# A change to a kernel

A Trainium2 kernel in raw Bass. Each change is traced through the code before it is run; then its result is given, and at the end why.

## The inputs

From the reference program:

~~~python
kernel_name = 'mk_gnn_preln_d1_gnn_r64_9ec9bb'
~~~

The reference program's inputs, by name, type and shape:

~~~text
x: float32 [10000, 512]
src: int32 [5000]
dst: int32 [5000]
L0_gnn_Wp0: float32 [512, 512]
L0_gnn_bp0: float32 [512]
L0_gnn_Wl0: float32 [512, 512]
L0_gnn_bl0: float32 [512]
L0_gnn_Wr0: float32 [512, 512]
L0_gnn_g0: float32 [512]
L0_gnn_be0: float32 [512]
L0_gnn_Wp1: float32 [512, 512]
L0_gnn_bp1: float32 [512]
L0_gnn_Wl1: float32 [512, 512]
L0_gnn_bl1: float32 [512]
L0_gnn_Wr1: float32 [512, 512]
L0_gnn_g1: float32 [512]
L0_gnn_be1: float32 [512]
L0_gnn_Wp2: float32 [512, 512]
L0_gnn_bp2: float32 [512]
L0_gnn_Wl2: float32 [512, 512]
L0_gnn_bl2: float32 [512]
L0_gnn_Wr2: float32 [512, 512]
~~~

## The kernel

This version passes the check below. Parts that the changes do not touch are left out, as marked.

~~~python
from contextlib import ExitStack
import concourse.bass as bass
from concourse import mybir
P = 128
ALU = mybir.AluOpType
ACT = mybir.ActivationFunctionType
F32 = mybir.dt.float32
F32R = mybir.dt.float32r
BF16 = mybir.dt.bfloat16
I32 = mybir.dt.int32
# ... lines 11 to 23 stand in the diff
AHEAD_RELU = 9
AHEAD_STATS = 8
# ... lines 26 to 35 left out
STEP_SHIFT_COLS = 8
STEP_SPLIT_R = 12
# ... lines 38 to 47 stand in the diff
    K = D // P
    NODE_TILES = -(-N // P)
    LAST_ROWS = N - (NODE_TILES - 1) * P
    GROUPS = EDGE_TILES // GROUP
    GROUP_ROWS = GROUP * EDGE_ROWS
    PAD_NODE = NODE_TILES * P
    TABLE_ROWS = PAD_NODE + P
    assert D == 512 and EDGE_TILES % GROUP == 0 and EDGE_ROWS <= P and PAD_NODE < P * P
    assert GROUP_ROWS % 2 == 0 and XT_RING * K * P <= K * GROUP_ROWS
    assert out.shape[0] == TABLE_ROWS
    with ExitStack() as ctx:
        def sb(name, shape, dt):
            return ctx.enter_context(nc.sbuf_tensor(name, shape, dt))
        def sem(name):
            return ctx.enter_context(nc.semaphore(name))
# ... lines 63 to 66 left out
        dst_table = nc.dram_tensor("dst_table", [EDGE_TILES, EDGE_ROWS], F32).ap()
        bank = [ctx.enter_context(nc.psum_tensor(f"bank{i}", [P, 512], F32)) for i in range(8)]
        stage = sb("stage", [P, K, D], F32)
        w_high = {m: sb(f"w_high_{m}", [P, K, D], F32R) for m in "plr"}
        w_low = {m: sb(f"w_low_{m}", [P, K, D], F32R) for m in "plr"}
        bias_z = sb("bias_z", [P, D], F32)
        bias_z_stage = sb("bias_z_stage", [P, D], F32)
        bias_p = sb("bias_p", [P, K], F32)
        bias_p_stage = sb("bias_p_stage", [P, K], F32)
        gain = sb("gain", [P, K], F32)
        shift = sb("shift", [P, K], F32)
# ... lines 78 to 124 stand in the diff
        rstd = sb("rstd", [P, IN_RING], F32)
        off = sb("off", [P, IN_RING], F32)
        consts = sem("consts")
        ones_done = sem("ones_done")
        pads_done = sem("pads_done")
# ... lines 130 to 132 left out
        rows_loaded = sem("rows_loaded")
        rows_float = sem("rows_float")
        rows_stored = sem("rows_stored")
        digits = sem("digits")
# ... lines 137 to 152 stand in the diff
        high_done = {m: sem(f"high_done_{m}") for m in "plr"}
        low_done = {m: sem(f"low_done_{m}") for m in "plr"}
# ... lines 155 to 181 left out
        e_xt_high = sem("e_xt_high")
# ... lines 183 to 195 stand in the diff
            return t // ring + 1
# ... lines 197 to 221 left out
        def _(sp):
# ... lines 223 to 229 left out
            def load_node(l, t):
                slot = t % IN_RING
                rows = LAST_ROWS if l == 0 and t == NODE_TILES - 1 else P
                if t >= IN_RING:
                    sp.wait_ge(n_xn, l * NODE_TILES + t - IN_RING + 1)
                source = x_in if l == 0 else node_z
                sp.dma_start(rows_in[0:rows, slot, :], source[t * P:t * P + rows, :]).then_inc(n_loaded[slot], DMA)
            def load_rows(c):
                tiles = EDGE_TILES // ROW_CHUNKS
                sp.wait_ge(rows_stored, DMA)
                sp.dma_start(dst_row[:, c * tiles:(c + 1) * tiles, :].rearrange("p t e -> p (t e)"),
                             dst_table[c * tiles:(c + 1) * tiles, :].rearrange("(a t) e -> a (t e)", a=1)
                             .to_broadcast([P, tiles * EDGE_ROWS])).then_inc(row_loaded[c], DMA)
            load_node(0, 0)
# ... lines 244 to 253 stand in the diff
            for t in range(4, IN_RING):
                load_node(0, t)
            sp.wait_ge(spare_cleared, 1)
            sp.dma_start(node_z[PAD_NODE:TABLE_ROWS, :], rows_out[:, 0, :]).then_inc(n_stored[0], DMA)
            sp.dma_start(out[PAD_NODE:TABLE_ROWS, :], rows_out[:, 0, :]).then_inc(n_stored[0], DMA)
            for l in range(LAYERS):
                target = node_z if l + 1 < LAYERS else out
                if l:
                    sp.wait_ge(e_added, DMA * EDGE_TILES * l)
# ... lines 263 to 267 left out
                for i in NODE_STEPS:
# ... lines 269 to 275 left out
                    if l == LAYERS - 1 and is_node(t):
                        slot = t % RES_RING
                        rows = LAST_ROWS if t == NODE_TILES - 1 else P
                        if t >= RES_RING:
                            sp.wait_ge(n_out, l * NODE_TILES + t - RES_RING + 1)
                        sp.dma_start(residual[0:rows, slot, :], x_in[t * P:t * P + rows, :]
                                     ).then_inc(res_loaded[slot], DMA)
                    t = i + AHEAD_XN
                    if is_node(t):
                        slot = t % XN_RING
                        sp.wait_ge(n_xn, l * NODE_TILES + t + 1)
                        sp.dma_start(node_x[t * P:(t + 1) * P, :], xn[:, slot, :]).then_inc(n_xn_stored[slot], DMA)
                    t = i + AHEAD_XN + IN_RING
                    if t >= IN_RING and is_node(t):
# ... lines 290 to 296 stand in the diff
                        sp.wait_ge(low_done["r"], K)
                        load_b("p", 0)
                    if i == STEP_LOAD_L:
                        sp.wait_ge(low_done["p"], K * (l + 1))
                        if l:
                            sp.wait_ge(shift_p_product, l)
                        load_b("l", l)
                if l + 1 < LAYERS:
                    sp.wait_ge(low_done["l"], K * (l + 1))
                    sp.wait_ge(e_product, l * EDGE_TILES + STEP_LOAD_R)
# ... lines 307 to 317 left out
            for s in range(1, OUT_RING):
                sp.wait_ge(n_stored[s], DMA * LAYERS * uses(NODE_TILES, OUT_RING, s))
            sp.wait_ge(e_added, DMA * EDGE_TILES * LAYERS)
        @block.gpsimd
        def _(pool):
            G = nc.gpsimd
            def triangle(buf, compare, sign=1):
                G.affine_select(out=buf[:], in_=ones[:], compare_op=compare, fill=0.0, base=0,
                                pattern=[[sign, P]], channel_multiplier=-sign).then_inc(consts, 1)
            G.memset(eps[:], EPS).then_inc(consts, 1)
# ... lines 328 to 345 stand in the diff
                pool.wait_ge(high_done["l"], K * l + k + 1)
                G.tensor_tensor(w_low["l"][:, k, :], stage[:, k, :], w_high["l"][:, k, :].bitcast(F32),
                                ALU.subtract).then_inc(low_done["l"], 1)
            def gather(l, t):
                slot = t % IN_RING
                if t >= IN_RING:
# ... lines 352 to 358 stand in the diff
                slot = t % OUT_RING
                pool.wait_ge(e_out, e + 1)
                if e:
                    pool.wait_ge(e_added, DMA * e)
                G.indirect_dma_start(
                    out=node_z if l + 1 < LAYERS else out,
                    out_offset=bass.IndirectOffsetOnAxis(ap=into_i[:, t:t + 1], axis=0),
# ... lines 366 to 389 stand in the diff
                        split_l(l, k)
                if l == LAYERS - 1:
                    pool.wait_ge(bias_z_done, l)
                    for t in range(NODE_TILES):
                        slot = t % RES_RING
                        pool.wait_ge(res_loaded[slot], DMA * turns(t, RES_RING))
                        G.tensor_tensor(residual[:, slot, :], residual[:, slot, :], bias_z[:], ALU.add
# ... lines 397 to 402 stand in the diff
                if l == 0:
                    pool.wait_ge(into_ready, 1)
# ... lines 405 to 416 left out
        def _(pe):
# ... lines 418 to 427 left out
            def node_product(l, t):
# ... lines 429 to 433 left out
                for k in range(K):
                    if t == 0:
                        pe.wait_ge(low_done["r"], K * l + k + 1)
                    psum = bank[4 + t % 4][:]
                    nc.tensor.matmul(psum, low[:, k, :], w_high["r"][:, k, :], start=(k == 0), stop=False)
                    nc.tensor.matmul(psum, high[:, k, :], w_low["r"][:, k, :], start=False, stop=False)
                    last = nc.tensor.matmul(psum, high[:, k, :], w_high["r"][:, k, :],
                                            start=False, stop=(k == K - 1))
                last.then_inc(n_product, 1)
            def count(t):
# ... lines 444 to 462 stand in the diff
                for m in range(K):
                    for k in range(K):
                        last = nc.tensor.matmul(bank[2][:, m:m + 1], stage[:, k, m * P:(m + 1) * P],
                                                shift[:, k:k + 1], start=(k == 0), stop=(k == K - 1))
                last.then_inc(shift_p_product, 1)
            def shift_z(l):
                pe.wait_ge(shift_cols_done, l)
                pe.wait_ge(e_h_pre, EDGE_TILES * l)
                for k in range(K):
                    pe.wait_ge(r_loaded[k], DMA * (l + 1))
                    last = nc.tensor.matmul(bank[3][:], shift_cols[:, k, :], stage[:, k, :],
# ... lines 474 to 486 left out
            def project(l, g, m):
# ... lines 488 to 496 left out
                for k in range(K):
                    nc.tensor.matmul(psum, w_high["p"][:, k, cols], low[:, k, :], start=(k == 0), stop=False)
                    nc.tensor.matmul(psum, w_high["p"][:, k, cols], high[:, k, :], start=False, stop=False)
                    last = nc.tensor.matmul(psum, w_low["p"][:, k, cols], high[:, k, :],
                                            start=False, stop=(k == K - 1))
                last.then_inc(e_projected, 1)
            def edge_product(l, t):
                e = l * EDGE_TILES + t
                g, i = t // GROUP, t % GROUP
                if i == 0:
                    pe.wait_ge(e_h_low, l * EDGE_TILES + (g + 1) * GROUP)
# ... lines 508 to 532 stand in the diff
                        node_turn(l, i + AHEAD_TURN)
                    if is_node(i):
# ... lines 535 to 542 stand in the diff
                    if l and i == STEP_SHIFT_P:
# ... lines 544 to 546 left out
                for t in range(EDGE_TURNS_AT, GROUP):
                    edge_turn(l, t)
                for m in range(GROUP):
                    project(l, 0, m)
                    edge_turn(l, GROUP + m)
                for s in range(EDGE_TILES):
                    g, i = s // GROUP, s % GROUP
                    if s + 2 * GROUP < EDGE_TILES:
                        edge_turn(l, s + 2 * GROUP)
# ... lines 556 to 564 stand in the diff
        def _(act):
            S = nc.scalar
            act.wait_ge(consts, CONSTS)
            def high_r(l, k):
# ... lines 569 to 572 left out
                S.activation(w_high["r"][:, k, :], stage[:, k, :], ACT.Identity,
                             scale=gain[:, k:k + 1] if l else 1.0).then_inc(high_done["r"], 1)
# ... lines 575 to 596 left out
            def node_norm(l, t):
# ... lines 598 to 603 left out
                S.activation(xn[:, to, :], rows_in[:, slot, :], ACT.Identity, bias=off[:, slot:slot + 1],
                             scale=rstd[:, slot:slot + 1]).then_inc(n_xn, 1)
            def edge_xt_high(l, t):
                e, g = l * EDGE_TILES + t, t // GROUP
                act.wait_ge(e_turned, e + 1)
                if t == GROUP:
                    act.wait_ge(n_product, NODE_TILES * (l + 1))
                if g >= 2 and t % GROUP == 0:
                    act.wait_ge(e_projected, l * EDGE_TILES + (g - 1) * GROUP)
                S.activation(edge_xt(xt_high, t),
# ... lines 614 to 633 stand in the diff
                    act.wait_ge(e_added, DMA * (e - OUT_RING + 1))
# ... lines 635 to 641 stand in the diff
                    if is_node(i + AHEAD_STD):
# ... lines 643 to 647 left out
                    if is_node(i + AHEAD_XN):
# ... lines 649 to 654 stand in the diff
                        high_l(l, i - STEP_SPLIT_L)
                    if 0 <= i - (NODE_TILES - EDGE_TURNS_AT) < EDGE_TURNS_AT:
                        edge_xt_high(l, i - (NODE_TILES - EDGE_TURNS_AT))
                for t in range(EDGE_TURNS_AT, GROUP):
                    edge_xt_high(l, t)
                for m in range(GROUP):
                    h_high_of(l, 0, m)
# ... lines 662 to 674 stand in the diff
        @block.vector
        def _(dve):
            V = nc.vector
            dve.wait_ge(consts, CONSTS)
            def low_of(m, l, k):
                dve.wait_ge(high_done[m], K * l + k + 1)
                V.scalar_tensor_tensor(out=w_low[m][:, k, :], in0=stage[:, k, :],
# ... lines 682 to 713 left out
            def node_out(l, t):
# ... lines 715 to 722 left out
                if l == LAYERS - 1:
                    dve.wait_ge(res_done, t + 1)
                    V.tensor_tensor(rows_out[:, slot, :], bank[4 + t % 4][:], residual[:, t % RES_RING, :], ALU.add
# ... lines 726 to 769 stand in the diff
                dve.wait_ge(affine_loaded, 2 * DMA * l)
                for k in range(K):
                    last = V.tensor_scalar(shift_cols[:, k, :], ones[:], shift[:, k:k + 1], None, ALU.mult)
                last.then_inc(shift_cols_done, 1)
            def bias_p_of(l):
                dve.wait_ge(bias_p_loaded, DMA * (l + 1))
                if l:
                    dve.wait_ge(shift_p_product, l)
                    V.tensor_tensor(bias_p[:], bank[2][:, 0:K], bias_p_stage[:], ALU.add).then_inc(bias_p_done, 1)
# ... lines 779 to 784 left out
            def edge_xt_low(l, t):
# ... lines 786 to 788 left out
                if l == 0:
                    last = V.scalar_tensor_tensor(out=low, in0=turned, scalar=0.0, in1=high,
                                                  op0=ALU.max, op1=ALU.subtract)
                else:
                    last = V.tensor_tensor(low, turned, high, ALU.subtract)
                last.then_inc(e_xt_low, 1)
            def h_pre_of(l, g, m):
                h = l * EDGE_TILES + g * GROUP + m
                dve.wait_ge(e_projected, h + 1)
                if l == 0 and g == 0 and m == 0:
# ... lines 799 to 819 stand in the diff
                for i in NODE_STEPS:
# ... lines 821 to 831 left out
                        node_off(l, i + AHEAD_STD)
# ... lines 833 to 848 stand in the diff
                    if 0 <= i - STEP_SPLIT_P < K:
# ... lines 850 to 852 left out
                    if l == 0 and i == STEP_SHARE:
                        dve.wait_ge(count_read, EDGE_TILES)
                        V.reciprocal(share[0:EDGE_ROWS, :], edge_count[0:EDGE_ROWS, :]).then_inc(share_done, 1)
                    if 0 <= i - (NODE_TILES - EDGE_TURNS_AT) < EDGE_TURNS_AT:
                        edge_xt_low(l, i - (NODE_TILES - EDGE_TURNS_AT))
                for t in range(EDGE_TURNS_AT, GROUP):
# ... lines 859 to 864 stand in the diff
                    g, i = s // GROUP, s % GROUP
                    if s + 2 * GROUP < EDGE_TILES:
# ... lines 867 to 876 stand in the diff
                        low_of("r", l + 1, s - STEP_SPLIT_R)
def kernel(**inputs):
# ... lines 879 to 883 left out
    def given(name, a):
        a = np.ascontiguousarray(a)
        arrays[name] = a
        return nc.dram_tensor(name, a.shape, mybir.dt.from_np(a.dtype), kind="ExternalInput").ap()
# ... lines 888 to 891 left out
    rows = edges // tiles
# ... lines 893 to 895 left out
    dst_rows = given("dst_rows", np.asarray(inputs["dst"]).reshape(tiles, rows))
# ... lines 897 to 913 left out
~~~

## The check

Each version is built for the chip and then run in the instruction-level simulator with its race detector on. The run must end, and the outputs must be finite and agree with the reference within bounds. A version can fail by a data race, a semaphore race, a deadlock, NaN or inf, wrong values, a read of memory that it has not written, or a refusal by the build. The simulator fills memory that was never written with NaN and refuses most reads of bytes that still belong to an earlier tile.

## Change 1, to the kernel above

~~~diff
--- before.py
+++ after.py
@@ -11,13 +11,15 @@
 EPS = 1e-5
 LAYERS = 3
 DMA = 16
-CONSTS = 7
+CONSTS = 8
 IN_RING = 8
 XN_RING = 4
 XT_RING = 3
 OUT_RING = 4
 RES_RING = 4
 HOT_RING = 4
+SORT_RING = 4
+PLACE_RING = 3
 STEP_RING = 4
 ROW_CHUNKS = 4
 GROUP = 4
@@ -38,10 +40,11 @@
 STEP_ROWS_FLOAT = -5
 STEP_LOAD_ROWS = -1
 STEP_RANK = 2
-STEP_PLACES = 43
-STEP_LOOKUP = 46
+STEP_SORT = 4
+STEP_SORTED = 45
+STEP_LOOKUP = 48
 LOOKUPS = 2
-STEP_SHARE = 70
+STEP_SHARE = 71
 def sage_kernel(nc, x_in, src_cols, dst_cols, dst_rows, weights, out):
     N, D = x_in.shape
     EDGE_TILES, EDGE_ROWS = dst_rows.shape
@@ -78,47 +81,64 @@
         shift_cols = sb("shift_cols", [P, K, P], F32)
         ones = sb("ones", [P, P], F32)
         ident = sb("ident", [P, P], F32)
-        below = sb("below", [P, P], F32)
+        after = sb("after", [P, P], F32)
         column_no = sb("column_no", [P, P], F32)
         spare_row = sb("spare_row", [P, 1], F32)
         first_node = sb("first_node", [P, 1], F32)
+        partition_no = sb("partition_no", [P, 1], F32)
         step_down = sb("step_down", [P, P], F32)
         eps = sb("eps", [P, 1], F32)
         dst_i = sb("dst_i", [P, EDGE_TILES], I32)
         src_i = sb("src_i", [P, EDGE_TILES], I32)
+        part_i = sb("part_i", [P, 4, EDGE_TILES], I32)
         hi_i = sb("hi_i", [P, EDGE_TILES], I32)
-        lo_i = sb("lo_i", [P, EDGE_TILES], I32)
-        into_i = sb("into_i", [P, EDGE_TILES], I32)
         dst_f = sb("dst_f", [P, EDGE_TILES], F32)
         hi_f = sb("hi_f", [P, EDGE_TILES], F32)
         lo_f = sb("lo_f", [P, EDGE_TILES], F32)
-        earlier = sb("earlier", [P, EDGE_TILES], F32)
+        key_f = sb("key_f", [P, EDGE_TILES], F32)
+        place = sb("place", [P, EDGE_TILES], F32)
+        number = sb("number", [P, 2, EDGE_TILES], F32)
+        values = sb("values", [P, EDGE_TILES, 4], BF16)
+        in_order = sb("in_order", [P, EDGE_TILES, 4], F32)
+        sorted_src_f = sb("sorted_src_f", [P, EDGE_TILES], F32)
+        sorted_src = sb("sorted_src", [P, EDGE_TILES], I32)
+        sorted_number = sb("sorted_number", [P, EDGE_TILES], F32)
+        sorted_lo = sb("sorted_lo", [P, EDGE_TILES], F32)
+        continues = sb("continues", [P, EDGE_TILES], F32)
         to_spare = sb("to_spare", [P, EDGE_TILES], F32)
         moved = sb("moved", [P, EDGE_TILES], F32)
         into_f = sb("into_f", [P, EDGE_TILES], F32)
+        into_i = sb("into_i", [P, EDGE_TILES], I32)
         edge_count = sb("edge_count", [P, EDGE_TILES], F32)
         share = sb("share", [P, EDGE_TILES], F32)
-        rows_i = sb("rows_i", [EDGE_TILES, EDGE_ROWS], I32)
-        rows_f = sb("rows_f", [EDGE_TILES, EDGE_ROWS], F32)
         hot = shift_cols[:].rearrange("p k c -> p (k c)").bitcast(BF16).rearrange(
             "p (r a c) -> p r a c", r=HOT_RING, a=2)
-        counts = sb("counts", [P, P], F32)
-        count_steps = sb("count_steps", [P, P], F32)
-        reached = sb("reached", [P, STEP_RING, EDGE_ROWS], F32)
         unused = sb("unused", [P, LOOKUPS, P], BF16)
         dst_row = sb("dst_row", [P, EDGE_TILES, EDGE_ROWS], F32)
-        same = sb("same", [P, 2, P], F32R)
+        carry = sb("carry", [P, EDGE_TILES, EDGE_ROWS], BF16)
         rows_in = sb("rows_in", [P, IN_RING, D], F32)
         xn = sb("xn", [P, XN_RING, D], F32)
         residual = sb("residual", [P, RES_RING, D], F32)
         rows_out = sb("rows_out", [P, OUT_RING, D], F32)
+        spare = [residual[:, i // 4, (i % 4) * P:(i % 4 + 1) * P] for i in range(9)]
+        rows_i = spare[0][0:EDGE_TILES, 0:EDGE_ROWS].bitcast(I32)
+        rows_f = spare[1][0:EDGE_TILES, 0:EDGE_ROWS]
+        row_keys = spare[2][0:EDGE_TILES, 0:EDGE_ROWS]
+        counts, count_steps, steps_lo_f = spare[3:6]
+        steps_i = [spare[i].bitcast(I32) for i in (6, 7)]
+        steps_b = spare[8].bitcast(BF16).rearrange("p (a c) -> p a c", a=2)
         xt_high = [sb(f"xt_high{i}", [P, K * GROUP_ROWS], F32R) for i in range(2)]
         xt_low = [sb(f"xt_low{i}", [P, K * GROUP_ROWS], F32R) for i in range(2)]
         h_pre = sb("h_pre", [P, 2, GROUP_ROWS], F32)
+        early = h_pre[:].rearrange("p a c -> p (a c)").bitcast(BF16)
+        nb_words, perm_words, reach_words = PLACE_RING * 2 * P, SORT_RING * EDGE_ROWS, STEP_RING * EDGE_ROWS
+        assert nb_words + perm_words + reach_words <= 4 * GROUP_ROWS
+        number_b = early[:, 0:nb_words].rearrange("p (r a c) -> p r a c", r=PLACE_RING, a=2)
+        perm = early[:, nb_words:nb_words + perm_words].rearrange("p (r c) -> p r c", r=SORT_RING)
+        reached = early[:, nb_words + perm_words:nb_words + perm_words + reach_words].rearrange(
+            "p (r c) -> p r c", r=STEP_RING)
         h_high = sb("h_high", [P, 2, K, GROUP_ROWS], F32R)
         h_low = sb("h_low", [P, 2, K, GROUP_ROWS], F32R)
-        p_high = sb("p_high", [P, 2, D], F32R)
-        p_low = sb("p_low", [P, 2, D], F32R)
         stats = sb("stats", [P, IN_RING, 6], F32)
         mean = sb("mean", [P, IN_RING, 2], F32)
         std = sb("std", [P, IN_RING], F32)
@@ -137,16 +157,26 @@
         hot_done = sem("hot_done")
         counted = sem("counted")
         counts_copied = sem("counts_copied")
+        steps_made = sem("steps_made")
         steps_product = sem("steps_product")
         steps_copied = sem("steps_copied")
         reached_done = sem("reached_done")
         looked_up = sem("looked_up")
-        steps_made = sem("steps_made")
         count_read = sem("count_read")
         share_done = sem("share_done")
         row_loaded = sems("row_loaded", ROW_CHUNKS)
-        row_ranked = sem("row_ranked")
-        into_steps = sem("into_steps")
+        keys_done = sem("keys_done")
+        values_done = sem("values_done")
+        placed = sem("placed")
+        perm_done = sem("perm_done")
+        number_b_done = sem("number_b_done")
+        tile_sorted = sem("tile_sorted")
+        row_sorted = sem("row_sorted")
+        carry_done = sem("carry_done")
+        order_steps = sem("order_steps")
+        number_done = sem("number_done")
+        next_product = sem("next_product")
+        src_ready = sem("src_ready")
         into_ready = sem("into_ready")
         r_loaded = sems("r_loaded", K)
         b_loaded = sem("b_loaded")
@@ -183,13 +213,10 @@
         e_xt_low = sem("e_xt_low")
         e_projected = sem("e_projected")
         e_h_pre = sem("e_h_pre")
+        e_h_sum = sem("e_h_sum")
         e_h_high = sem("e_h_high")
         e_h_low = sem("e_h_low")
         e_product = sem("e_product")
-        e_p_high = sem("e_p_high")
-        e_p_low = sem("e_p_low")
-        e_same = sem("e_same")
-        e_summed = sem("e_summed")
         e_out = sem("e_out")
         e_added = sem("e_added")
         def turns(t, ring):
@@ -244,10 +271,10 @@
             load_r(0)
             for t in range(1, 4):
                 load_node(0, t)
-            sp.wait_ge(pads_done, 3)
+            sp.wait_ge(pads_done, 2)
             sp.dma_start(dst_i[0:EDGE_ROWS, :], dst_cols).then_inc(graph_loaded, DMA)
             sp.dma_start(src_i[0:EDGE_ROWS, :], src_cols).then_inc(graph_loaded, DMA)
-            sp.dma_start(rows_i[:], dst_rows).then_inc(rows_loaded, DMA)
+            sp.dma_start(rows_i, dst_rows).then_inc(rows_loaded, DMA)
             sp.dma_start(bias_z[:], weights[0]["bl"].rearrange("(a n) -> a n", a=1).to_broadcast([P, D])
                          ).then_inc(bias_z_loaded, DMA)
             sp.dma_start(bias_p_stage[:], weights[0]["bp"]).then_inc(bias_p_loaded, DMA)
@@ -290,7 +317,7 @@
                         load_node(l, t)
                     if l == 0 and i == STEP_ROWS_FLOAT:
                         sp.wait_ge(rows_float, 1)
-                        sp.dma_start(dst_table, rows_f[:]).then_inc(rows_stored, DMA)
+                        sp.dma_start(dst_table, row_keys).then_inc(rows_stored, DMA)
                     if l == 0 and 0 <= i - STEP_LOAD_ROWS < ROW_CHUNKS:
                         load_rows(i - STEP_LOAD_ROWS)
                     if l == 0 and i == 1:
@@ -328,18 +355,23 @@
             G.memset(ones[:], 1.0).then_inc(ones_done, 1)
             pool.wait_ge(ones_done, 1)
             triangle(ident, ALU.is_equal)
-            triangle(below, ALU.is_gt, -1)
             G.memset(dst_i[:], PAD_NODE).then_inc(pads_done, 1)
             G.memset(src_i[:], 0).then_inc(pads_done, 1)
-            G.memset(earlier[:], 1.0).then_inc(pads_done, 1)
+            G.memset(continues[:], 1.0).then_inc(pads_done, 1)
+            G.memset(in_order[:], 0.0).then_inc(pads_done, 1)
+            G.memset(carry[:], 0.0).then_inc(pads_done, 1)
             G.iota(column_no[:], pattern=[[1, P]], base=0, channel_multiplier=0,
                    allow_small_or_imprecise_dtypes=True).then_inc(consts, 1)
             G.iota(spare_row[:], pattern=[[1, 1]], base=PAD_NODE, channel_multiplier=1,
                    allow_small_or_imprecise_dtypes=True).then_inc(consts, 1)
-            G.iota(first_node[:], pattern=[[1, 1]], base=0, channel_multiplier=P,
+            G.iota(partition_no[:], pattern=[[1, 1]], base=0, channel_multiplier=1,
+                   allow_small_or_imprecise_dtypes=True).then_inc(consts, 1)
+            G.iota(first_node[:], pattern=[[1, 1]], base=1, channel_multiplier=P,
                    allow_small_or_imprecise_dtypes=True).then_inc(consts, 1)
             G.affine_select(out=step_down[:], in_=ones[:], compare_op=ALU.is_equal, fill=0.0, base=-1,
                             pattern=[[1, P]], channel_multiplier=-1).then_inc(next_done, 1)
+            G.affine_select(out=after[:], in_=ones[:], compare_op=ALU.is_equal, fill=0.0, base=1,
+                            pattern=[[1, P]], channel_multiplier=-1).then_inc(consts, 1)
             G.memset(rows_out[:, 0, :], 0.0).then_inc(spare_cleared, 1)
             G.memset(rows_out[:, 1:OUT_RING, :], 0.0).then_inc(consts, 1)
             def split_l(l, k):
@@ -352,7 +384,7 @@
                     pool.wait_ge(e_turned, l * EDGE_TILES + t - IN_RING + 1)
                 G.indirect_dma_start(
                     out=rows_in[:, slot, :], out_offset=None, in_=node_x,
-                    in_offset=bass.IndirectOffsetOnAxis(ap=src_i[:, t:t + 1], axis=0)
+                    in_offset=bass.IndirectOffsetOnAxis(ap=sorted_src[:, t:t + 1], axis=0)
                 ).then_inc(e_gathered[slot], DMA)
             def add_rows(l, t):
                 e = l * EDGE_TILES + t
@@ -366,24 +398,42 @@
                     in_=rows_out[:, slot, :], in_offset=None, compute_op=ALU.add
                 ).then_inc(e_added, DMA)
             pool.wait_ge(consts, CONSTS)
-            pool.wait_ge(digits, 6)
-            for t in range(EDGE_TILES):
+            def count_masks(t):
+                if t == 0:
+                    pool.wait_ge(digits, 5)
                 if t >= HOT_RING:
                     pool.wait_ge(counted, t - HOT_RING + 1)
                 for a, digit in enumerate((hi_f, lo_f)):
                     last = G.tensor_scalar(hot[:, t % HOT_RING, a, :], column_no[:], digit[:, t:t + 1], None,
                                            ALU.is_equal)
                 last.then_inc(hot_done, 1)
-            for k in range(K):
-                split_l(0, k)
-            for t in range(EDGE_TILES):
-                if t == 0:
-                    for c in range(ROW_CHUNKS):
-                        pool.wait_ge(row_loaded[c], DMA)
+            def order_mask(t):
+                pool.wait_ge(placed, t + 1)
+                if t >= SORT_RING:
+                    pool.wait_ge(tile_sorted, t - SORT_RING + 1)
+                G.tensor_scalar(perm[0:EDGE_ROWS, t % SORT_RING, :], column_no[0:EDGE_ROWS, 0:EDGE_ROWS],
+                                place[0:EDGE_ROWS, t:t + 1], None, ALU.is_equal).then_inc(perm_done, 1)
+            def carry_of(t):
+                pool.wait_ge(row_sorted, t + 1)
+                G.tensor_tensor(carry[:, t, 1:EDGE_ROWS], dst_row[:, t, 1:EDGE_ROWS], dst_row[:, t, 0:EDGE_ROWS - 1],
+                                ALU.is_equal).then_inc(carry_done, 1)
+            def reach_mask(t):
                 if t >= STEP_RING:
                     pool.wait_ge(looked_up, t - STEP_RING + 1)
                 G.tensor_scalar(reached[:, t % STEP_RING, :], dst_row[:, t, :], first_node[:], None, ALU.is_ge
                                 ).then_inc(reached_done, 1)
+            pool.wait_ge(pads_done, 5)
+            for t in range(EDGE_TILES + 4):
+                if t < EDGE_TILES:
+                    count_masks(t)
+                if 0 <= t - 2 < EDGE_TILES:
+                    order_mask(t - 2)
+                if 0 <= t - 4 < EDGE_TILES:
+                    carry_of(t - 4)
+            for k in range(K):
+                split_l(0, k)
+            for t in range(EDGE_TILES):
+                reach_mask(t)
             for l in range(LAYERS):
                 if 0 < l < LAYERS - 1:
                     for k in range(K):
@@ -397,6 +447,8 @@
                                         ).then_inc(res_done, 1)
                         if 0 <= t - STEP_SPLIT_L - 2 < K:
                             split_l(l, t - STEP_SPLIT_L - 2)
+                if l == 0:
+                    pool.wait_ge(src_ready, 1)
                 all_xn_stored(pool, l)
                 for t in range(2 * IN_RING):
                     gather(l, t)
@@ -444,19 +496,40 @@
                 pe.wait_ge(hot_done, t + 1)
                 nc.tensor.matmul(bank[2][:, 0:P], hot[:, t % HOT_RING, 0, :], hot[:, t % HOT_RING, 1, :],
                                  start=(t == 0), stop=(t == EDGE_TILES - 1)).then_inc(counted, 1)
-            def steps_of_counts():
+            def sort(t):
+                pe.wait_ge(perm_done, t + 1)
+                pe.wait_ge(number_b_done, t + 1)
+                if t == 0:
+                    pe.wait_ge(values_done, 4)
+                if t >= 1:
+                    pe.wait_ge(row_sorted, t)
+                order = perm[0:EDGE_ROWS, t % SORT_RING, :]
+                nc.tensor.matmul(bank[2][0:EDGE_ROWS, P + 4 * t:P + 4 * t + 4], order, values[0:EDGE_ROWS, t, :],
+                                 start=True, stop=True)
+                for a in range(2):
+                    last = nc.tensor.matmul(bank[3][:, 0:EDGE_ROWS], number_b[0:EDGE_ROWS, t % PLACE_RING, a, :],
+                                            order, start=(a == 0), stop=(a == 1))
+                last.then_inc(tile_sorted, 1)
+            def next_and_steps():
+                pe.wait_ge(number_done, 1)
+                pe.wait_ge(row_sorted, EDGE_TILES)
+                nc.tensor.matmul(bank[3][0:EDGE_ROWS, P:P + EDGE_TILES], after[0:EDGE_ROWS, 0:EDGE_ROWS],
+                                 sorted_number[0:EDGE_ROWS, :], start=True, stop=True).then_inc(next_product, 1)
                 pe.wait_ge(steps_made, 1)
                 pe.wait_ge(counts_copied, 1)
-                nc.tensor.matmul(bank[3][:, 0:P], step_down[:], counts[:], start=True, stop=True
+                nc.tensor.matmul(bank[2][:, 0:P], step_down[:], counts, start=True, stop=True
                                  ).then_inc(steps_product, 1)
             def lookup(t):
                 pe.wait_ge(reached_done, t + 1)
                 if t == 0:
                     pe.wait_ge(steps_copied, 1)
+                    pe.wait_ge(into_ready, 1)
                 if t >= 2:
                     pe.wait_ge(count_read, t - 1)
-                nc.tensor.matmul(bank[2 + t % 2][0:EDGE_ROWS, 0:P], reached[:, t % STEP_RING, :], count_steps[:],
-                                 start=True, stop=True).then_inc(looked_up, 1)
+                for a in range(2):
+                    last = nc.tensor.matmul(bank[2 + t % 2][0:EDGE_ROWS, 0:P], reached[:, t % STEP_RING, :],
+                                            steps_b[:, a, :], start=(a == 0), stop=(a == 1))
+                last.then_inc(looked_up, 1)
             def shift_p(l):
                 pe.wait_ge(b_loaded, DMA * (2 * l + 1))
                 pe.wait_ge(affine_loaded, 2 * DMA * l)
@@ -508,25 +581,15 @@
                 if t == 0:
                     pe.wait_ge(low_done["l"], K * (l + 1))
                     pe.wait_ge(n_out, NODE_TILES * (l + 1))
-                if e >= 2:
-                    pe.wait_ge(e_p_low, e - 1)
-                psum, rows = bank[4 + t % 2][0:EDGE_ROWS, :], slice(i * EDGE_ROWS, (i + 1) * EDGE_ROWS)
+                if t >= 4:
+                    pe.wait_ge(e_out, e - 3)
+                psum, rows = bank[4 + t % 4][0:EDGE_ROWS, :], slice(i * EDGE_ROWS, (i + 1) * EDGE_ROWS)
                 for m in range(K):
                     high, low = h_high[:, g % 2, m, rows], h_low[:, g % 2, m, rows]
                     nc.tensor.matmul(psum, low, w_high["l"][:, m, :], start=(m == 0), stop=False)
                     nc.tensor.matmul(psum, high, w_low["l"][:, m, :], start=False, stop=False)
                     last = nc.tensor.matmul(psum, high, w_high["l"][:, m, :], start=False, stop=(m == K - 1))
                 last.then_inc(e_product, 1)
-            def edge_sum(l, t):
-                e = l * EDGE_TILES + t
-                pe.wait_ge(e_same, e + 1)
-                pe.wait_ge(e_p_low, e + 1)
-                if e >= 2:
-                    pe.wait_ge(e_out, e - 1)
-                psum, mask = bank[6 + t % 2][0:EDGE_ROWS, :], same[0:EDGE_ROWS, t % 2, 0:EDGE_ROWS]
-                nc.tensor.matmul(psum, mask, p_low[0:EDGE_ROWS, t % 2, :], start=True, stop=False)
-                nc.tensor.matmul(psum, mask, p_high[0:EDGE_ROWS, t % 2, :], start=False, stop=True
-                                 ).then_inc(e_summed, 1)
             for l in range(LAYERS):
                 for i in NODE_STEPS:
                     if is_node(i + AHEAD_TURN):
@@ -535,8 +598,10 @@
                         node_product(l, i)
                     if l == 0 and 0 <= i < EDGE_TILES:
                         count(i)
-                    if l == 0 and i == STEP_PLACES + 1:
-                        steps_of_counts()
+                    if l == 0 and 0 <= i - STEP_SORT < EDGE_TILES:
+                        sort(i - STEP_SORT)
+                    if l == 0 and i == STEP_SORTED + 1:
+                        next_and_steps()
                     if l == 0 and STEP_LOOKUP <= i < STEP_LOOKUP + EDGE_TILES // LOOKUPS:
                         for q in range(LOOKUPS):
                             lookup((i - STEP_LOOKUP) * LOOKUPS + q)
@@ -556,9 +621,6 @@
                     if g + 1 < GROUPS:
                         project(l, g + 1, i)
                     edge_product(l, s)
-                    if s >= 1:
-                        edge_sum(l, s - 1)
-                edge_sum(l, EDGE_TILES - 1)
                 if l + 1 < LAYERS:
                     shift_z(l + 1)
         @block.scalar
@@ -614,20 +676,25 @@
                              bank[edge_bank(t)][:].rearrange("p (k m) -> p k m", k=K)[:, :, 0:EDGE_ROWS],
                              ACT.Identity if l else ACT.Relu).then_inc(e_xt_high, 1)
             def h_high_of(l, g, m):
-                act.wait_ge(e_h_pre, l * EDGE_TILES + g * GROUP + m + 1)
+                act.wait_ge(e_h_sum, l * EDGE_TILES + g * GROUP + m + 1)
                 if g >= 2 and m == 0:
                     act.wait_ge(e_product, l * EDGE_TILES + (g - 1) * GROUP)
                 S.activation(h_high[:, g % 2, m, :], h_pre[:, m % 2, :], ACT.Identity).then_inc(e_h_high, 1)
-            def p_high_of(l, t):
-                e = l * EDGE_TILES + t
-                act.wait_ge(e_product, e + 1)
-                if e >= 2:
-                    act.wait_ge(e_summed, e - 1)
-                S.activation(p_high[0:EDGE_ROWS, t % 2, :], bank[4 + t % 2][0:EDGE_ROWS, :], ACT.Identity
-                             ).then_inc(e_p_high, 1)
+            def number_b_of(t):
+                if t == 0:
+                    act.wait_ge(values_done, 4)
+                if t >= PLACE_RING:
+                    act.wait_ge(tile_sorted, t - PLACE_RING + 1)
+                for a in range(2):
+                    last = S.activation(number_b[0:EDGE_ROWS, t % PLACE_RING, a, :], ones[0:EDGE_ROWS, :],
+                                        ACT.Identity, scale=number[0:EDGE_ROWS, a, t:t + 1])
+                last.then_inc(number_b_done, 1)
+            def sorted_row(t):
+                act.wait_ge(tile_sorted, t + 1)
+                S.activation(dst_row[:, t, :], bank[3][:, 0:EDGE_ROWS], ACT.Identity).then_inc(row_sorted, 1)
             def edge_out(l, t):
                 e, slot = l * EDGE_TILES + t, t % OUT_RING
-                act.wait_ge(e_summed, e + 1)
+                act.wait_ge(e_product, e + 1)
                 if e == 0:
                     act.wait_ge(share_done, 1)
                 if t >= OUT_RING:
@@ -635,7 +702,7 @@
                 else:
                     act.wait_ge(n_stored[slot], DMA * ((l + 1) * uses(NODE_TILES, OUT_RING, slot)
                                                        + (2 if slot == 0 else 0)))
-                S.activation(rows_out[0:EDGE_ROWS, slot, :], bank[6 + t % 2][0:EDGE_ROWS, :], ACT.Identity,
+                S.activation(rows_out[0:EDGE_ROWS, slot, :], bank[4 + t % 4][0:EDGE_ROWS, :], ACT.Identity,
                              scale=share[0:EDGE_ROWS, t:t + 1]).then_inc(e_out, 1)
             for l in range(LAYERS):
                 for i in NODE_STEPS:
@@ -649,6 +716,10 @@
                         node_norm(l, i + AHEAD_XN)
                     if l == 0 and -K <= i < 0:
                         high_r(0, i + K)
+                    if l == 0 and 0 <= i - STEP_SORT - 1 < EDGE_TILES:
+                        sorted_row(i - STEP_SORT - 1)
+                    if l == 0 and 0 <= i - STEP_RANK < EDGE_TILES:
+                        number_b_of(i - STEP_RANK)
                     if 0 <= i - STEP_SPLIT_P < K:
                         high_p(l, i - STEP_SPLIT_P)
                     if 0 <= i - STEP_SPLIT_L < K:
@@ -662,13 +733,12 @@
                     edge_xt_high(l, GROUP + m)
                 for s in range(EDGE_TILES):
                     g, i = s // GROUP, s % GROUP
+                    if s >= 1:
+                        edge_out(l, s - 1)
                     if s + 2 * GROUP < EDGE_TILES:
                         edge_xt_high(l, s + 2 * GROUP)
                     if g + 1 < GROUPS:
                         h_high_of(l, g + 1, i)
-                    p_high_of(l, s)
-                    if s >= 1:
-                        edge_out(l, s - 1)
                     if l + 1 < LAYERS and 0 <= s - STEP_SPLIT_R < K:
                         high_r(l + 1, s - STEP_SPLIT_R)
                 edge_out(l, EDGE_TILES - 1)
@@ -726,44 +796,80 @@
                                     ).then_inc(n_out, 1)
                 else:
                     V.tensor_tensor(rows_out[:, slot, :], bank[4 + t % 4][:], bias_z[:], ALU.add).then_inc(n_out, 1)
-            def rows_to_float():
+            def keys_along_rows():
                 dve.wait_ge(rows_loaded, DMA)
-                V.tensor_copy(rows_f[:], rows_i[:]).then_inc(rows_float, 1)
+                V.tensor_copy(rows_f, rows_i).then_inc(keys_done, 1)
+                dve.wait_ge(keys_done, 1)
+                V.scalar_tensor_tensor(out=row_keys, in0=rows_f, scalar=float(P),
+                                       in1=column_no[0:EDGE_TILES, 0:EDGE_ROWS], op0=ALU.mult, op1=ALU.add
+                                       ).then_inc(rows_float, 1)
             def graph_digits():
                 dve.wait_ge(graph_loaded, 2 * DMA)
                 V.tensor_copy(dst_f[:], dst_i[:]).then_inc(digits, 1)
                 V.tensor_scalar(hi_i[:], dst_i[:], 7, None, ALU.arith_shift_right).then_inc(digits, 1)
-                V.tensor_scalar(lo_i[:], dst_i[:], 127, None, ALU.bitwise_and).then_inc(digits, 1)
+                for a, (i, mask) in enumerate(((src_i, (P - 1) * P), (src_i, P - 1), (dst_i, (P - 1) * P), (dst_i, P - 1))):
+                    last = V.tensor_scalar(part_i[:, a, :], i[:], mask, None, ALU.bitwise_and)
+                last.then_inc(digits, 1)
                 dve.wait_ge(digits, 3)
                 V.tensor_copy(hi_f[:], hi_i[:]).then_inc(digits, 1)
-                V.tensor_copy(lo_f[:], lo_i[:]).then_inc(digits, 1)
-                V.tensor_scalar(to_spare[:], dst_f[:], -1.0, spare_row[:], ALU.mult, ALU.add).then_inc(digits, 1)
+                V.tensor_copy(lo_f[:], part_i[:, 3, :]).then_inc(digits, 1)
+                V.tensor_copy(number[:, 0, :], part_i[:, 2, :]).then_inc(digits, 1)
+                for a in range(3):
+                    last = V.tensor_copy(values[:, :, a], part_i[:, a, :])
+                last.then_inc(values_done, 1)
+                dve.wait_ge(digits, 6)
+                V.tensor_scalar(number[:, 1, :], lo_f[:], 1.0, None, ALU.add).then_inc(values_done, 1)
+                V.tensor_scalar(key_f[:], dst_f[:], float(P), partition_no[:], ALU.mult, ALU.add).then_inc(values_done, 1)
+                dve.wait_ge(values_done, 3)
+                V.tensor_copy(values[:, :, 3], number[:, 1, :]).then_inc(values_done, 1)
             def rank(t):
                 dve.wait_ge(row_loaded[t // (EDGE_TILES // ROW_CHUNKS)], DMA)
                 V.scalar_tensor_tensor(out=unused[0:EDGE_ROWS, 0, 0:EDGE_ROWS], in0=dst_row[0:EDGE_ROWS, t, :],
-                                       scalar=dst_f[0:EDGE_ROWS, t:t + 1], in1=below[0:EDGE_ROWS, 0:EDGE_ROWS],
-                                       op0=ALU.is_equal, op1=ALU.mult, accum_out=earlier[0:EDGE_ROWS, t:t + 1]
-                                       ).then_inc(row_ranked, 1)
+                                       scalar=key_f[0:EDGE_ROWS, t:t + 1], in1=ones[0:EDGE_ROWS, 0:EDGE_ROWS],
+                                       op0=ALU.is_lt, op1=ALU.mult, accum_out=place[0:EDGE_ROWS, t:t + 1]
+                                       ).then_inc(placed, 1)
             def make_steps():
                 dve.wait_ge(next_done, 1)
                 V.tensor_tensor(step_down[:], ident[:], step_down[:], ALU.subtract).then_inc(steps_made, 1)
+            def edges_in_order():
+                dve.wait_ge(tile_sorted, EDGE_TILES)
+                dve.wait_ge(counted, EDGE_TILES)
+                V.tensor_copy(in_order[0:EDGE_ROWS].rearrange("p t c -> p (t c)"),
+                              bank[2][0:EDGE_ROWS, P:P + 4 * EDGE_TILES]).then_inc(order_steps, 1)
+                V.tensor_copy(counts, bank[2][:, 0:P]).then_inc(counts_copied, 1)
+                dve.wait_ge(order_steps, 1)
+                V.tensor_tensor(sorted_number[:], in_order[:, :, 2], in_order[:, :, 3], ALU.add).then_inc(number_done, 1)
+                V.tensor_tensor(sorted_src_f[:], in_order[:, :, 0], in_order[:, :, 1], ALU.add).then_inc(order_steps, 1)
+                V.tensor_scalar(sorted_lo[:], in_order[:, :, 3], -1.0, None, ALU.add).then_inc(order_steps, 1)
+                dve.wait_ge(order_steps, 3)
+                V.tensor_copy(sorted_src[:], sorted_src_f[:]).then_inc(src_ready, 1)
+                dve.wait_ge(number_done, 1)
+                V.tensor_scalar(to_spare[:], sorted_number[:], -1.0, spare_row[:], ALU.mult, ALU.add
+                                ).then_inc(order_steps, 1)
             def places():
-                dve.wait_ge(row_ranked, EDGE_TILES)
-                V.scalar_tensor_tensor(out=moved[:], in0=earlier[:], scalar=0.0, in1=to_spare[:], op0=ALU.is_gt,
-                                       op1=ALU.mult).then_inc(into_steps, 1)
-                dve.wait_ge(into_steps, 1)
-                V.tensor_tensor(into_f[:], moved[:], dst_f[:], ALU.add).then_inc(into_steps, 1)
-                dve.wait_ge(into_steps, 2)
+                dve.wait_ge(next_product, 1)
+                V.tensor_tensor(continues[0:EDGE_ROWS, :], bank[3][0:EDGE_ROWS, P:P + EDGE_TILES],
+                                sorted_number[0:EDGE_ROWS, :], ALU.is_equal).then_inc(order_steps, 1)
+                dve.wait_ge(steps_product, 1)
+                V.tensor_copy(count_steps, bank[2][:, 0:P]).then_inc(order_steps, 1)
+                dve.wait_ge(order_steps, 6)
+                V.scalar_tensor_tensor(out=moved[:], in0=to_spare[:], scalar=1.0, in1=continues[:], op0=ALU.add,
+                                       op1=ALU.mult).then_inc(order_steps, 1)
+                V.tensor_copy(steps_i[0], count_steps).then_inc(order_steps, 1)
+                dve.wait_ge(order_steps, 8)
+                V.scalar_tensor_tensor(out=into_f[:], in0=sorted_number[:], scalar=-1.0, in1=moved[:], op0=ALU.add,
+                                       op1=ALU.add).then_inc(order_steps, 1)
+                V.tensor_scalar(steps_i[1], steps_i[0], P - 1, None, ALU.bitwise_and).then_inc(order_steps, 1)
+                dve.wait_ge(order_steps, 10)
                 V.tensor_copy(into_i[:], into_f[:]).then_inc(into_ready, 1)
-                dve.wait_ge(counted, EDGE_TILES)
-                V.tensor_copy(counts[:], bank[2][:, 0:P]).then_inc(counts_copied, 1)
-            def copy_steps():
-                dve.wait_ge(steps_product, 1)
-                V.tensor_copy(count_steps[:], bank[3][:, 0:P]).then_inc(steps_copied, 1)
+                V.tensor_copy(steps_lo_f, steps_i[1]).then_inc(order_steps, 1)
+                dve.wait_ge(order_steps, 11)
+                V.tensor_tensor(steps_b[:, 0, :], count_steps, steps_lo_f, ALU.subtract)
+                V.tensor_copy(steps_b[:, 1, :], steps_lo_f).then_inc(steps_copied, 1)
             def read_count(t):
                 dve.wait_ge(looked_up, t + 1)
                 V.scalar_tensor_tensor(out=unused[0:EDGE_ROWS, t % LOOKUPS, :], in0=column_no[0:EDGE_ROWS, :],
-                                       scalar=lo_f[0:EDGE_ROWS, t:t + 1], in1=bank[2 + t % 2][0:EDGE_ROWS, 0:P],
+                                       scalar=sorted_lo[0:EDGE_ROWS, t:t + 1], in1=bank[2 + t % 2][0:EDGE_ROWS, 0:P],
                                        op0=ALU.is_equal, op1=ALU.mult, accum_out=edge_count[0:EDGE_ROWS, t:t + 1]
                                        ).then_inc(count_read, 1)
             def shift_columns(l):
@@ -799,21 +905,18 @@
                     dve.wait_ge(bias_p_done, 1)
                 V.tensor_scalar(h_pre[:, m % 2, :], bank[2 + m % 2][:, 0:GROUP_ROWS], bias_p[:, m:m + 1], 0.0,
                                 ALU.add, ALU.max).then_inc(e_h_pre, 1)
+            def h_sum_of(l, g, m):
+                h = l * EDGE_TILES + g * GROUP + m
+                dve.wait_ge(e_h_pre, h + 1)
+                if h == 0:
+                    dve.wait_ge(carry_done, EDGE_TILES)
+                V.tensor_tensor_scan(h_pre[:, m % 2, :],
+                                     carry[:, g * GROUP:(g + 1) * GROUP, :].rearrange("p t e -> p (t e)"),
+                                     h_pre[:, m % 2, :], 0.0, ALU.mult, ALU.add).then_inc(e_h_sum, 1)
             def h_low_of(l, g, m):
                 dve.wait_ge(e_h_high, l * EDGE_TILES + g * GROUP + m + 1)
                 V.tensor_tensor(h_low[:, g % 2, m, :], h_pre[:, m % 2, :], h_high[:, g % 2, m, :].bitcast(F32),
                                 ALU.subtract).then_inc(e_h_low, 1)
-            def p_low_of(l, t):
-                e = l * EDGE_TILES + t
-                dve.wait_ge(e_p_high, e + 1)
-                V.tensor_tensor(p_low[0:EDGE_ROWS, t % 2, :], bank[4 + t % 2][0:EDGE_ROWS, :],
-                                p_high[0:EDGE_ROWS, t % 2, :].bitcast(F32), ALU.subtract).then_inc(e_p_low, 1)
-            def mask(l, t):
-                e = l * EDGE_TILES + t
-                if e >= 2:
-                    dve.wait_ge(e_summed, e - 1)
-                V.tensor_scalar(same[0:EDGE_ROWS, t % 2, 0:EDGE_ROWS], dst_row[0:EDGE_ROWS, t, :],
-                                dst_f[0:EDGE_ROWS, t:t + 1], None, ALU.is_equal).then_inc(e_same, 1)
             for l in range(LAYERS):
                 if l:
                     bias_z_of(l)
@@ -833,16 +936,16 @@
                     if l == 0 and -K <= i < 0:
                         low_of("r", 0, i + K)
                     if l == 0 and i == STEP_ROWS_FLOAT:
-                        rows_to_float()
+                        keys_along_rows()
                     if l == 0 and i == -1:
                         graph_digits()
                         make_steps()
                     if l == 0 and 0 <= i - STEP_RANK < EDGE_TILES:
                         rank(i - STEP_RANK)
-                    if l == 0 and i == STEP_PLACES:
+                    if l == 0 and i == STEP_SORTED:
+                        edges_in_order()
+                    if l == 0 and i == STEP_SORTED + 2:
                         places()
-                    if l == 0 and i == STEP_PLACES + 2:
-                        copy_steps()
                     if l == 0 and STEP_LOOKUP <= i - 1 < STEP_LOOKUP + EDGE_TILES // LOOKUPS:
                         for q in range(LOOKUPS):
                             read_count((i - 1 - STEP_LOOKUP) * LOOKUPS + q)
@@ -859,6 +962,7 @@
                     edge_xt_low(l, t)
                 for m in range(GROUP):
                     h_pre_of(l, 0, m)
+                    h_sum_of(l, 0, m)
                     h_low_of(l, 0, m)
                     edge_xt_low(l, GROUP + m)
                 for s in range(EDGE_TILES):
@@ -867,10 +971,8 @@
                         edge_xt_low(l, s + 2 * GROUP)
                     if g + 1 < GROUPS:
                         h_pre_of(l, g + 1, i)
-                    mask(l, s)
-                    if g + 1 < GROUPS:
+                        h_sum_of(l, g + 1, i)
                         h_low_of(l, g + 1, i)
-                    p_low_of(l, s)
                     if l + 1 < LAYERS and s == STEP_SHIFT_COLS:
                         shift_columns(l + 1)
                     if l + 1 < LAYERS and 0 <= s - STEP_SPLIT_R < K:
~~~

### Trace

1. Hunks in order.
- Constants: `CONSTS` 7 to 8, new `SORT_RING`, `PLACE_RING`; steps `STEP_SORT` 4, `STEP_SORTED` 45, `STEP_LOOKUP` 48, `STEP_SHARE` 71.
- Buffers: `below`, `lo_i`, `earlier`, `same`, `p_high`, `p_low` go; sort buffers and `carry` come; nine `spare` views alias `residual`; `number_b`, `perm`, `reached` alias `h_pre`.
- Semaphores: sort chain added, the `e_p_*`, `e_same`, `e_summed` set removed, `e_h_sum` added.
- SP: `pads_done` 2; `row_keys` stored.
- Pool: new pads, iotas, `after`; gather by `sorted_src`; interleaved `count_masks`, `order_mask`, `carry_of`, then `reach_mask`.
- PE: `sort` into banks 2 and 3, `next_and_steps`, two-part `lookup`; `edge_product` on banks 4 to 7; `edge_sum` gone.
- ACT: `number_b_of`, `sorted_row`; `edge_out` reads banks 4 to 7.
- DVE: keys, digits, `rank`, `edges_in_order`, `places`, `h_sum_of`; `mask` and `p_low_of` gone.

2. Do the constants add up? `consts` increments: eps, ident, `column_no`, `spare_row`, `partition_no`, `first_node`, `after`, `rows_out[:, 1:OUT_RING]`: 8. `pads_done`: 5 increments, first two are `dst_i` and `src_i`, which the SP wait of 2 needs, and Pool awaits 5. Closed.

3. Sizes. The old schedule put `rank` at 2 and `STEP_PLACES` at 43, so EDGE_TILES is about 40; lookups then take 20 steps, 48 to 67, and `STEP_SHARE` 71 follows the last read at 68. `P + 4 * EDGE_TILES` = 288 columns, within a bank. With EDGE_ROWS near 125, `early` needs 768 + 500 + 500 = 1768 of 2000 elements, which the assertion guards. Removed bytes are about 13.5 KB (8 KB of `p_high`/`p_low`, 1 KB `same`, 2 KB `reached`, others); added about 13.0 KB, 10 KB of it `carry`. Space closes.

4. Digit counts. `digits`: `dst_f` 1, `hi_i` 2, last part 3, `hi_f` 4, `lo_f` 5, `number[:, 0]` 6. Pool's wait of 5 covers `hi_f`, `lo_f`. `values_done`: parts 1, `number[:, 1]` 2, `key_f` 3, wait 3, `values[:, :, 3]` 4; PE and ACT wait for 4. Values are multiples of 128 up to 127*128, or at most 128, so exact in BF16. Keys `dst*128 + p` stay below 2^24 because PAD_NODE < P*P. Closed.

5. Is the permutation right? `rank` sums `key < key_f` into `place`, distinct keys give distinct places. `perm[p, j]` is 1 where j = place[p]; `number_b` has dst high plus lo+1 in two matmuls. Bank 3 gets dst+1 in order on all partitions. `dst_row[:, t]` is overwritten by `sorted_row(t)` after `tile_sorted`, which follows `perm_done`, `placed` and hence the `rank(t)` read. `after` is 1 where 1 + j - p = 0, so row j receives number j+1. Rows that continue go to PAD_NODE + p: (spare - number + 1) + number - 1. Pad rows with number 0 give the same. Sound.

6. Deadlock in the interleave? At trip t Pool makes hot t, then perm t-2, then waits `row_sorted` ≥ t-3 for `carry_of(t-4)`. `sort(t-4)` stands on PE at step t after `count(t)`, whose hot mask was issued earlier in that trip. `number_b_of(t-2)` on ACT at step t needs `tile_sorted` ≥ t-4, given by `sort(t-5)` on PE step t-1. `sort(t)` needs `row_sorted` ≥ t, from `sorted_row(t-1)` on ACT step t+4, whose own wait is for `sort(t-1)`. Last trip: `sort(39)` at step 43, `edges_in_order` at 45. No printed cycle.

7. What shares bank 2 while `count` accumulates? `count(t)` writes `bank[2][:, 0:P]` with `start=(t == 0), stop=(t == EDGE_TILES - 1)`: one group open through PE steps 0 to 39. The new `sort(t)` writes `bank[2][0:EDGE_ROWS, P + 4 * t:P + 4 * t + 4]` with `start=True`, at steps 4 to 43, in the middle of that group. The Trainium skill's PSUM page says that the first-matmul flag clears the written bits of the whole 2 KiB bank on each quadrant touched, whatever columns are written, and a later matmul without it overwrites where the bit is clear. EDGE_ROWS near 125 touches all four quadrants.
Hand run: step 3, counts hold tiles 0..3. Step 4: `count(4)` adds, then `sort(0)` clears the bits of columns 0:128. Step 5: `count(5)` has start False, bits clear, so it overwrites: counts are tile 5 only. `sort(1)` clears again. Step 20: `count(20)` replaces everything. Step 39: `count(39)` overwrites; `counts` hold tile 39 alone. PE order makes this certain. The already written sort columns keep their data, as clearing touches bits only, so the order itself is intact.

8. Does anything repair the counts? `V.tensor_copy(counts, bank[2][:, 0:P])` copies them as they are; `next_and_steps` takes differences by node block, and `lookup` with `read_count` restores exactly the count of an edge's node. For a node absent from tile 39 this is 0. The step splitting keeps negatives right through `bitwise_and` with 127, so the 0 is exact.

9. What follows? `V.reciprocal(share[0:EDGE_ROWS, :], edge_count[0:EDGE_ROWS, :])` takes 1/0 = inf for every edge whose destination is missing from tile 39. A tile has at most 128 edges against roughly 40 tiles and over seventy node tiles, so nearly all edges are such. `edge_out` multiplies the product by `scale=share`, giving inf, or NaN on an exact 0, and `add_rows` adds that to `node_z`. By the page's rule, non-finite values appear in layer 0.

10. Remaining `order_steps` waits: copy 1, `sorted_src_f` 2, `sorted_lo` 3, `to_spare` 4, `continues` 5, `count_steps` 6, `moved` 7, `steps_i[0]` 8, `into_f` 9, `steps_i[1]` 10, `steps_lo_f` 11; waits 1, 3, 6, 8, 10, 11 fit. PE's write to `bank[2]` in `next_and_steps` waits for `counts_copied`, and lookups wait for `steps_copied` and `into_ready`. No bank conflict.

11. Edge phase. The scan waits `e_h_pre` and `carry_done`, ACT waits `e_h_sum`; carry column 0 is 0 from the memset, so each tile restarts. `edge_product` reuses bank 4 + t % 4 after `e_out` ≥ e-3, which is edge e-4. The `spare` views in `residual` are dead long before the last layer's loads. `h_pre` is first written on DVE after its `read_count` trips. Sound.

12. Weighing: the synchronisation and space checks close; the bank-wide clearing by `sort` inside the open `count` group is certain on every schedule. By the page, it makes counts zero for most edges, and the reciprocal turns them into inf. The forecast is inf or NaN.

Verdict before the run: it produces NaN or inf (chance of passing: 7 in 100).

### Result

The version was refused by the build.

~~~text
AssertionError: tensor_tensor on nc.gpsimd: is_equal with in0 dt.float32, in1 dt.float32 and out dt.bfloat16 has no Pool-engine datapath: with a floating-point out the Pool engine runs only pow, or add, subtract and mult on floating-point inputs (neuron-cc: NCC_IBIR766 "the Pool engine only supports pow/add/subtract/mult for float TensorTensor", or NCC_IXCG966 / NCC_IXCG083 when in0 is a 32- or 64-bit integer); use nc.vector.tensor_tensor
  line 1013, in kernel: sage_kernel(nc, x, src_cols, dst_cols, dst_rows, weights, out)
  line 348, in sage_kernel: @block.gpsimd
  line 432, in _: carry_of(t - 4)
  line 418, in carry_of: G.tensor_tensor(carry[:, t, 1:EDGE_ROWS], dst_row[:, t, 1:EDGE_ROWS], dst_row[:, t, 0:EDGE_ROWS - 1],
~~~

## Trying a fix

The message refuses `carry_of`: `G.tensor_tensor` with `ALU.is_equal` on F32 `dst_row` into BF16 `carry`. With a floating-point output, the Pool engine runs only pow, add, subtract and mult for two tensors. Change 1 added that call; the Pool masks by `G.tensor_scalar` are another instruction. A repair must give the comparison to DVE, after every `row_sorted`. One DVE instruction covers all tiles, so `carry_done` becomes 1; late placement blocks no earlier step. `reach_mask` relied on the wait inside `carry_of` and needs its own. The refusal also hid step 7's fault: `sort` starts groups in bank 2 while `count` accumulates there. Bank 3 has free columns and no open group between sorts, so the four-column results belong there, read after `sorted_row` has finished with that bank.

~~~diff
--- before.py
+++ after.py
@@ -414,9 +414,6 @@
                 G.tensor_scalar(perm[0:EDGE_ROWS, t % SORT_RING, :], column_no[0:EDGE_ROWS, 0:EDGE_ROWS],
                                 place[0:EDGE_ROWS, t:t + 1], None, ALU.is_equal).then_inc(perm_done, 1)
-            def carry_of(t):
+            def reach_mask(t):
                 pool.wait_ge(row_sorted, t + 1)
-                G.tensor_tensor(carry[:, t, 1:EDGE_ROWS], dst_row[:, t, 1:EDGE_ROWS], dst_row[:, t, 0:EDGE_ROWS - 1],
-                                ALU.is_equal).then_inc(carry_done, 1)
-            def reach_mask(t):
                 if t >= STEP_RING:
                     pool.wait_ge(looked_up, t - STEP_RING + 1)
@@ -424,11 +421,9 @@
                                 ).then_inc(reached_done, 1)
             pool.wait_ge(pads_done, 5)
-            for t in range(EDGE_TILES + 4):
+            for t in range(EDGE_TILES + 2):
                 if t < EDGE_TILES:
                     count_masks(t)
                 if 0 <= t - 2 < EDGE_TILES:
                     order_mask(t - 2)
-                if 0 <= t - 4 < EDGE_TILES:
-                    carry_of(t - 4)
             for k in range(K):
                 split_l(0, k)
@@ -505,5 +500,5 @@
                     pe.wait_ge(row_sorted, t)
                 order = perm[0:EDGE_ROWS, t % SORT_RING, :]
-                nc.tensor.matmul(bank[2][0:EDGE_ROWS, P + 4 * t:P + 4 * t + 4], order, values[0:EDGE_ROWS, t, :],
+                nc.tensor.matmul(bank[3][0:EDGE_ROWS, P + 4 * t:P + 4 * t + 4], order, values[0:EDGE_ROWS, t, :],
                                  start=True, stop=True)
                 for a in range(2):
@@ -834,7 +829,8 @@
             def edges_in_order():
                 dve.wait_ge(tile_sorted, EDGE_TILES)
+                dve.wait_ge(row_sorted, EDGE_TILES)
                 dve.wait_ge(counted, EDGE_TILES)
                 V.tensor_copy(in_order[0:EDGE_ROWS].rearrange("p t c -> p (t c)"),
-                              bank[2][0:EDGE_ROWS, P:P + 4 * EDGE_TILES]).then_inc(order_steps, 1)
+                              bank[3][0:EDGE_ROWS, P:P + 4 * EDGE_TILES]).then_inc(order_steps, 1)
                 V.tensor_copy(counts, bank[2][:, 0:P]).then_inc(counts_copied, 1)
                 dve.wait_ge(order_steps, 1)
@@ -906,9 +902,12 @@
                 V.tensor_scalar(h_pre[:, m % 2, :], bank[2 + m % 2][:, 0:GROUP_ROWS], bias_p[:, m:m + 1], 0.0,
                                 ALU.add, ALU.max).then_inc(e_h_pre, 1)
+            def carry_all():
+                V.tensor_tensor(carry[:, :, 1:EDGE_ROWS], dst_row[:, :, 1:EDGE_ROWS], dst_row[:, :, 0:EDGE_ROWS - 1],
+                                ALU.is_equal).then_inc(carry_done, 1)
             def h_sum_of(l, g, m):
                 h = l * EDGE_TILES + g * GROUP + m
                 dve.wait_ge(e_h_pre, h + 1)
                 if h == 0:
-                    dve.wait_ge(carry_done, EDGE_TILES)
+                    dve.wait_ge(carry_done, 1)
                 V.tensor_tensor_scan(h_pre[:, m % 2, :],
                                      carry[:, g * GROUP:(g + 1) * GROUP, :].rearrange("p t e -> p (t e)"),
@@ -947,4 +946,5 @@
                     if l == 0 and i == STEP_SORTED + 2:
                         places()
+                        carry_all()
                     if l == 0 and STEP_LOOKUP <= i - 1 < STEP_LOOKUP + EDGE_TILES // LOOKUPS:
                         for q in range(LOOKUPS):
~~~

DVE accepts the comparison, and `edges_in_order` has already waited for every `row_sorted`, so `carry_all` reads finished rows; the clearing of `carry` precedes it through `perm_done` and `tile_sorted`. In bank 3 the last sort column is `P + 4 * EDGE_TILES`, inside 512, and `next_and_steps` overwrites those columns only after `number_done`. No buffer grows. The PE, ACT and DVE blocks come after Pool's, so another refusal may still show there; that is the main doubt. Chance of passing: 66 in 100.

The patched version passed the check.

The run confirms that the build accepts the comparison on DVE and that the patched version passes in the simulator; it was not run on a chip. The patch cures the refusal. It gives up Pool's tile-by-tile comparison beside the sort; "A repair must give the comparison to DVE, after every `row_sorted`" is too strong. A DVE call per tile behind its own `row_sorted` was another place, and the message also leaves Pool a subtraction followed by a `G.tensor_scalar` test for zero. The move to bank 3 was not run alone. "the last sort column is `P + 4 * EDGE_TILES`" gives the exclusive end: the last column lies one lower. `next_and_steps` overwrites just the first `EDGE_TILES` sort columns.

## Why change 1 failed

The deciding rule comes from the build's message: legality on Pool depends on the instruction form, the operation and the input and output dtypes together. Before the change, the printed equality tests over `dst_row` ran on the Vector engine, in `mask` by `V.tensor_scalar` and in `rank` by `V.scalar_tensor_tensor`, and Pool's printed two-tensor calls took just sums and differences of F32 data. So no such comparison reached Pool.

On a chip. The build refuses this version, so no program exists and nothing reaches a chip.

The trace in hindsight. No step tested `carry_of` for legality. Step 6 followed its semaphore wait and step 11 its column 0, so the Pool engine was assumed to run the two-tensor comparison. The printed lines show the engine (`G`), the operation and both dtypes. The Pool `tensor_tensor` calls printed before the change use `ALU.subtract` and `ALU.add`, which was a cue to ask.

Steps 7 to 9 named a second fault, in the counts. By the PSUM page's bank-wide clearing the reasoning holds for the chip, but its end in inf was not run: the build stopped first, and the patched version moves the values product to `bank[3]`. Step 12 ranked it first, and its forecast of inf or NaN was wrong for this run, since a refusal by the build precedes any value. The counts recomputed in steps 2 and 4 hold, as do the `order_steps` totals of step 10.

To carry over. When a change adds a `tensor_tensor` on `nc.gpsimd`, check its operation and its input and output dtypes: by this message, with a floating-point output Pool runs only pow, or add, subtract and mult on floating-point inputs, so a comparison is refused there. Settle such build rules before ranking faults in values.
